# A change to a kernel

A Trainium2 kernel in Tile for eight cores. Each change is traced through the code before it is run; then its result is given, and at the end why.

## The inputs

From the reference program:

~~~python
kernel_name = 'mk_conv_preact_d2_conv_nchw512_2547f3'
~~~

The reference program's inputs, by name, type and shape, before any split over the cores:

~~~text
x: bfloat16 [4, 512, 64, 64]
L0_conv_norm_g: bfloat16 [512]
L0_conv_norm_b: bfloat16 [512]
L0_conv_in_proj_w: bfloat16 [512, 128]
L0_conv_conv_w: bfloat16 [256, 4]
L0_conv_conv_b: bfloat16 [256]
L0_conv_x_proj_w: bfloat16 [40, 256]
L0_conv_dt_proj_w: bfloat16 [256, 8]
L0_conv_dt_proj_b: bfloat16 [256]
L0_conv_A_log: bfloat16 [256, 16]
L0_conv_D_param: bfloat16 [256]
L0_conv_out_proj_w: bfloat16 [128, 256]
L0_conv_proj_w: bfloat16 [512, 512]
L0_conv_proj_b: bfloat16 [512]
L0_conv_skip_scale: bfloat16 [1]
L1_conv_w_qkv: bfloat16 [1536, 512]
L1_conv_b_qkv: bfloat16 [1536]
L1_conv_w_out: bfloat16 [512, 512]
L1_conv_b_out: bfloat16 [512]
~~~

## The kernel

This version passes the check below.

~~~python
import concourse.bass as bass
from concourse import mybir
F32 = mybir.dt.float32
BF = mybir.dt.bfloat16
A = mybir.AluOpType
AF = mybir.ActivationFunctionType
AX = mybir.AxisListType
GROUPS = [list(range(8))]
NB, L, BLK, NBLK, CH, NCH, CT, NS = 4, 4096, 1024, 4, 2048, 2, 256, 16
TT = BLK // 128
EXPSET = "natural_log_exp_and_others"
def input_shard_spec():
    return {}
def kernel(tc, ins, outs):
    with tc.manual_schedule(engines={mybir.EngineType.Activation}):
        _kernel(tc, ins, outs)
def _kernel(tc, ins, outs):
    nc = tc.nc
    from contextlib import ExitStack
    with ExitStack() as es:
        wp = es.enter_context(tc.tile_pool(name="wp", bufs=1))
        sp = es.enter_context(tc.tile_pool(name="sp", bufs=1))
        pp = es.enter_context(tc.psum_pool(name="pp", bufs=1))
        _body(tc, nc, ins, outs[0], wp, sp, pp)
def _body(tc, nc, ins, out, wp, sp, pp):
    v, s, g, t, sy = nc.vector, nc.scalar, nc.gpsimd, nc.tensor, nc.sync
    xv = ins["x"][:, :, :, :].rearrange("b c h w -> b c (h w)")
    ov = out[:, :, :, :].rearrange("b c h w -> b c (h w)")
    pid = sy.partition_id()
    hoff = (pid & 1) * 128
    ooff = 128 - hoff
    def W(shape, name, dt=BF):
        return wp.tile(shape, dt, name=name)
    def S(shape, name, bufs=1, dt=BF, tag=None):
        return sp.tile(shape, dt, name=name, tag=tag or name, bufs=bufs)
    def M():
        return pp.tile([128, 512], F32, name="m", tag="m", bufs=2)
    def MB():
        return pp.tile([128, 8, 128], BF, name="m", tag="m", bufs=2)
    def tok_load(b):
        xt = S([128, 4, NCH, CT], "xt", 2)
        for k in range(NCH):
            src = xv[b].rearrange("(ck p) l -> p ck l", p=128)
            sy.dma_start(out=xt[:, :, k, :], in_=src[:, :, bass.ds(pid * CT + k * CH, CT)])
        return xt
    xts = {0: tok_load(0)}
    def load(shape, name, src, dt=BF):
        tl = W(shape, name, dt)
        sy.dma_start(out=tl[:], in_=src)
        return tl
    inw = [
        load([128, 128], "inw0", ins["L0_conv_in_proj_w"][bass.ds(hoff, 128), :]),
        load([128, 128], "inw1", ins["L0_conv_in_proj_w"][bass.ds(ooff, 128), :]),
        load([128, 128], "inwz", ins["L0_conv_in_proj_w"][bass.ds(hoff + 256, 128), :]),
    ]
    offs = [hoff, ooff]
    cw = [load([128, 4], f"cw{i}", ins["L0_conv_conv_w"][bass.ds(o, 128), :]) for i, o in enumerate(offs)]
    def col(name, key, off):
        return load([128, 1], name, ins[key][bass.ds(off, 128)].unsqueeze(1))
    cb = [col(f"cb{i}", "L0_conv_conv_b", o) for i, o in enumerate(offs)]
    xp = [load([40, 128], f"xp{i}", ins["L0_conv_x_proj_w"][:, bass.ds(o, 128)]) for i, o in enumerate(offs)]
    dtw = load([128, 8], "dtw", ins["L0_conv_dt_proj_w"][bass.ds(hoff, 128), :])
    dtb = col("dtb", "L0_conv_dt_proj_b", hoff)
    alog = load([128, 16], "alog", ins["L0_conv_A_log"][bass.ds(hoff, 128), :])
    dpar = col("dpar", "L0_conv_D_param", hoff)
    def ch4(name, key):
        return load([128, 4], name, ins[key][:].rearrange("(k p) -> p k", p=128))
    ng = ch4("ng", "L0_conv_norm_g")
    nb = ch4("nb", "L0_conv_norm_b")
    pb = ch4("pb", "L0_conv_proj_b")
    bo = ch4("bo", "L1_conv_b_out")
    bv = load([128, 4], "bv", ins["L1_conv_b_qkv"][1024:1536].rearrange("(k p) -> p k", p=128))
    skb = load([128, 1], "skb", ins["L0_conv_skip_scale"][:].unsqueeze(0).broadcast_to([128, 1]))
    bqk = W([128, 1024], "bqk")
    g.memset(bqk[:], 0.0)
    sy.dma_start(out=bqk[0:1, :], in_=ins["L1_conv_b_qkv"][0:1024].unsqueeze(0))
    opw = load([128, 256], "opw", ins["L0_conv_out_proj_w"][:, :])
    def load_rows(key):
        src = ins[key][:, :].rearrange("(k p) c -> p k c", p=128)
        tl = S([128, src.shape[1], 512], "stg", tag="jc")
        sy.dma_start(out=tl[:], in_=src)
        return tl
    s.preload_act_table_set(EXPSET)
    idn = W([128, 128], "idn")
    g.memset(idn[:], 1.0)
    g.affine_select(idn[:], idn[:], pattern=[[-1, 128]], compare_op=A.is_equal, fill=0.0, base=0, channel_multiplier=1)
    ones = W([128, 128], "ones")
    g.memset(ones[:], 1.0 / 512)
    e0 = W([128, 128], "e0")
    g.memset(e0[:], 0.0)
    g.memset(e0[0:1, :], 1.0)
    gm = W([128, 128], "gm", F32)
    g.memset(gm[:], 1.0 / 128)
    gmv = gm[:].rearrange("p (a b) -> p a b", b=16)
    g.affine_select(gmv, gmv, pattern=[[-16, 8], [0, 16]], compare_op=A.is_ge, fill=0.0, base=0, channel_multiplier=1)
    g.affine_select(gmv, gmv, pattern=[[16, 8], [0, 16]], compare_op=A.is_ge, fill=0.0, base=15, channel_multiplier=-1)
    eps5 = W([128, 1], "eps5", F32)
    g.memset(eps5[:], 1e-5)
    one1 = W([128, 1], "one1", F32)
    g.memset(one1[:], 1.0)
    mt = W([128, 4, 128], "mt")
    g.memset(mt[:], 0.0)
    def f32col(name, src, n=1):
        tl = W([128, n], name, F32)
        v.tensor_copy(tl[:], src[:])
        return tl
    cwf = [f32col(f"cwf{i}", cw[i], 4) for i in range(2)]
    cbf = [f32col(f"cbf{i}", cb[i]) for i in range(2)]
    dtbf = f32col("dtbf", dtb)
    ngf, nbf = f32col("ngf", ng, 4), f32col("nbf", nb, 4)
    bof, bvf = f32col("bof", bo, 4), f32col("bvf", bv, 4)
    an = W([128, 16], "an", F32)
    s.activation(an[:], alog[:], AF.Exp)
    v.tensor_scalar(an[:], an[:], -1.0, None, A.mult)
    ddiag = W([128, 128], "ddiag")
    v.tensor_scalar(ddiag[:], idn[:], dpar[:, 0:1], None, A.mult)
    sdiag = W([128, 128], "sdiag")
    v.tensor_scalar(sdiag[:], idn[:], skb[:, 0:1], None, A.mult)
    wx, wc, xpt = [], [], []
    for hf in range(2):
        ws = S([128, 4, 128], f"ws{hf}", tag="ja" if hf else "jb")
        for j in range(4):
            v.tensor_scalar(ws[:, j, :], inw[hf][:], cwf[hf][:, j : j + 1], None, A.mult)
        ps = MB()
        for j in range(4):
            t.transpose(ps[:, j, :], ws[:, j, :], idn[:])
        tl = W([128, 4, 128], f"wx{hf}")
        v.tensor_copy(tl[:], ps[:, 0:4, :])
        wx.append(tl)
    ps = MB()
    t.transpose(ps[:, 0, :], inw[2][:], idn[:])
    for hf in range(2):
        t.transpose(ps[:, 1 + hf, 0:40], xp[hf][:], idn[0:40, 0:40])
    t.transpose(ps[0:8, 3, :], dtw[:], idn[:])
    wz = W([128, 128], "wz")
    v.tensor_copy(wz[:], ps[:, 0, :])
    for hf in range(2):
        tl = W([128, 32], f"xpt{hf}")
        v.tensor_copy(tl[:], ps[:, 1 + hf, 8:40])
        xpt.append(tl)
    dtwt = W([8, 128], "dtwt")
    v.tensor_copy(dtwt[:], ps[0:8, 3, :])
    ps = M()
    for hf in range(2):
        t.matmul(ps[:, hf * 128 : hf * 128 + 128], xp[hf][0:8, :], dtwt[:], start=True, stop=True)
    for hf in range(2):
        tl = W([128, 128], f"wc{hf}")
        v.tensor_copy(tl[:], ps[:, hf * 128 : hf * 128 + 128])
        wc.append(tl)
    opt = W([128, 2, 128], "opt")
    prt = W([128, 4, 512], "prt")
    qkt = W([128, 4, 1536], "qkt")
    wot = W([128, 4, 512], "wot")
    pbias = W([128, 4], "pbias", F32)
    def weights_job():
        ps = MB()
        for h in range(2):
            t.transpose(ps[:, h, :], opw[:, h * 128 : h * 128 + 128], idn[:])
        v.tensor_copy(opt[:], ps[:, 0:2, :])
        yield
        raw = S([128, 4, 512], "prraw", tag="ja")
        prw = load_rows("L0_conv_proj_w")
        for o2 in range(2):
            ps = MB()
            for o in range(2):
                for ck in range(4):
                    t.transpose(ps[:, o * 4 + ck, :], prw[:, o2 * 2 + o, ck * 128 : ck * 128 + 128], idn[:])
            for o in range(2):
                ot = o2 * 2 + o
                v.tensor_copy(raw[:, :, ot * 128 : ot * 128 + 128], ps[:, o * 4 : o * 4 + 4, :])
            yield
        psb = M()
        for ot in range(4):
            for ck in range(4):
                t.matmul(psb[:, ot : ot + 1], raw[:, ck, ot * 128 : ot * 128 + 128], nb[:, ck : ck + 1], start=ck == 0, stop=ck == 3)
        v.tensor_tensor(pbias[:], psb[:, 0:4], pb[:], A.add)
        yield
        gt = S([128, 4, 512], "prg", tag="jb")
        for ck in range(4):
            v.tensor_scalar(gt[:, ck, :], raw[:, ck, :], ngf[:, ck : ck + 1], None, A.mult)
        psw = M()
        for ck in range(4):
            t.matmul(psw[:], ones[:], gt[:, ck, :], start=ck == 0, stop=ck == 3)
        for ck in range(4):
            v.tensor_tensor(prt[:, ck, :], gt[:, ck, :], psw[:], A.subtract)
        yield
        qkw = load_rows("L1_conv_w_qkv")
        for o2 in range(6):
            ps = MB()
            for o in range(2):
                for ck in range(4):
                    t.transpose(ps[:, o * 4 + ck, :], qkw[:, o2 * 2 + o, ck * 128 : ck * 128 + 128], idn[:])
            for o in range(2):
                ot = o2 * 2 + o
                v.tensor_copy(qkt[:, :, ot * 128 : ot * 128 + 128], ps[:, o * 4 : o * 4 + 4, :])
            yield
        wow = load_rows("L1_conv_w_out")
        wo2 = S([128, 4, 512], "wo2", tag="ja")
        for o in range(4):
            g.tensor_copy(wo2[:, o, :].rearrange("q (h d) -> q h d", h=8), wow[:, o, :].rearrange("q (d h) -> q h d", h=8))
        for o2 in range(2):
            ps = MB()
            for o in range(2):
                for p in range(4):
                    t.transpose(ps[:, o * 4 + p, :], wo2[:, o2 * 2 + o, p * 128 : p * 128 + 128], idn[:])
            for o in range(2):
                ot = o2 * 2 + o
                v.tensor_copy(wot[:, :, ot * 128 : ot * 128 + 128], ps[:, o * 4 : o * 4 + 4, :])
            yield
    def gather(dst, src, pattern):
        with tc.collective(replica_groups=GROUPS, shared_outs=[dst], sems=1) as cc:
            inc = cc.remote_dma_broadcast_einops(dst, src, remote_sem=cc.sems[0], repeat=pattern)
            cc.wait_inc(cc.sems[0], inc, acquire=[dst])
    def alltoall(pairs, full):
        with tc.collective(replica_groups=GROUPS, shared_outs=[full], sems=1) as cc:
            inc = 0
            for dst, src in pairs:
                inc += cc.remote_dma_broadcast_einops(dst, src, remote_sem=cc.sems[0], rearrange="R p S i -> S p R i")
            cc.wait_inc(cc.sems[0], inc, acquire=[full])
    def group_stats(xt3, nm):
        st6 = S([128, 4, 6], "st6", 2, F32)
        for ck in range(4):
            v.bn_stats(st6[:, ck, :], xt3[:, ck, :])
        mv = S([128, 4, 2], "mv", 2, F32)
        for ck in range(4):
            v.bn_aggr(mv[:, ck, :], st6[:, ck, :])
        my = S([128, 4, 2], "my" + nm, 2, F32)
        sq = S([128, 4], "sq4", 2, F32)
        v.tensor_tensor(sq[:], mv[:, :, 0], mv[:, :, 0], A.mult)
        v.tensor_copy(my[:, :, 0], mv[:, :, 0])
        v.tensor_tensor(my[:, :, 1], sq[:], mv[:, :, 1], A.add)
        sg = S([128, 8, 8], "sg" + nm, 2, F32)
        gather(sg[:], my[:].rearrange("p a b -> p (a b)"), "R p f -> S p R f")
        yield
        ps = M()
        for r in range(8):
            t.matmul(ps[:, 0:8], gm[:], sg[:, r, :], start=r == 0, stop=r == 7)
        gs = S([128, 4, 2], "gs", 2, F32)
        v.tensor_copy(gs[:], ps[:, 0:8].rearrange("p (a b) -> p a b", b=2))
        ab = S([128, 2, 4], "ab" + nm, 2, F32)
        var = S([128, 4], "var4", 2, F32)
        v.tensor_tensor(var[:], gs[:, :, 0], gs[:, :, 0], A.mult)
        v.tensor_tensor(var[:], gs[:, :, 1], var[:], A.subtract)
        s.activation(var[:], var[:], AF.Ln, bias=eps5[:, 0:1])
        s.activation(ab[:, 0, :], var[:], AF.Exp, scale=-0.5)
        v.scalar_tensor_tensor(ab[:, 1, :], gs[:, :, 0], -1.0, ab[:, 0, :], A.mult, A.mult)
        yield ab
    xns, xncs = {}, {}
    def front(b):
        xt = xts[b]
        xt3 = xt[:].rearrange("p c k i -> p c (k i)")
        ab = None
        for r in group_stats(xt3, "x"):
            if r is None:
                yield
            else:
                ab = r
        xf = S([128, 4, 512], "xf", tag="ja")
        for ck in range(4):
            v.tensor_scalar(xf[:, ck, :], xt3[:, ck, :], ab[:, 0, ck : ck + 1], ab[:, 1, ck : ck + 1], A.mult, A.add)
        sq = S([128, 4, 512], "xsq", tag="jb")
        v.tensor_tensor(sq[:], xf[:], xf[:], A.mult)
        yield
        pm = M()
        for ck in range(4):
            t.matmul(pm[:], ones[:], xf[:, ck, :], start=ck == 0, stop=ck == 3)
        pe = M()
        for ck in range(4):
            t.matmul(pe[:], ones[:], sq[:, ck, :], start=ck == 0, stop=ck == 3)
        mb = S([128, 512], "mb")
        v.tensor_copy(mb[:], pm[:])
        var = S([128, 512], "varx", 1, F32)
        s.activation(var[:], pm[:], AF.Square)
        v.tensor_tensor(var[:], pe[:], var[:], A.subtract)
        yield
        s.activation(var[:], var[:], AF.Ln, bias=eps5[:, 0:1])
        rs = S([128, 512], "rs")
        s.activation(rs[:], var[:], AF.Exp, scale=-0.5)
        v.tensor_tensor(xf[:], xf[:], mb[:].unsqueeze(1).broadcast_to([128, 4, 512]), A.subtract)
        yield
        v.tensor_tensor(xf[:], xf[:], rs[:].unsqueeze(1).broadcast_to([128, 4, 512]), A.mult)
        xd = S([128, 4, 2, 512], "xd", tag="jc")
        xn = S([128, 4, 512], "xn", 2)
        for ck in range(4):
            v.tensor_scalar(xn[:, ck, :], xf[:, ck, :], ngf[:, ck : ck + 1], nbf[:, ck : ck + 1], A.mult, A.add)
        for d in range(2):
            v.tensor_copy(xd[:, :, d, :], xn[:])
        xns[b] = xn
        yield
        xnc = S([128, 3 + L], "xnc", 2)
        v.memset(xnc[:, 0:3], 0.0)
        dst = xnc[:, 3 : 3 + L].rearrange("p (k r i) -> p k r i", k=NCH, r=8)
        src = xd[:].rearrange("p c d (k i) -> p k (c d) i", k=NCH)
        alltoall([(dst[:, k], src[:, k]) for k in range(NCH)], xnc[:])
        xncs[b] = xnc
        if b + 1 < NB:
            xts[b + 1] = tok_load(b + 1)
        yield
    preps = {}
    def prep(b, k):
        xnc = xncs[b]
        xc = [S([128, BLK], f"xc{i}", 2 - i) for i in range(2)]
        zs = S([128, BLK], "zs", 2)
        for hf in range(2):
            for q in range(2):
                ps = M()
                o = k * BLK + q * 512
                for j in range(4):
                    t.matmul(ps[:], wx[hf][:, j, :], xnc[:, o + j : o + j + 512], start=j == 0, stop=j == 3)
                s.activation(xc[hf][:, q * 512 : q * 512 + 512], ps[:], AF.Silu, bias=cbf[hf][:, 0:1])
        for q in range(2):
            ps = M()
            o = k * BLK + q * 512 + 3
            t.matmul(ps[:], wz[:], xnc[:, o : o + 512], start=True, stop=True)
            s.activation(zs[:, q * 512 : q * 512 + 512], ps[:], AF.Silu)
        s.preload_act_table_set(EXPSET)
        yield
        dt = S([128, BLK], "dt", 2, F32)
        dtx = S([128, BLK], "dtx")
        for q in range(2):
            sl = slice(q * 512, q * 512 + 512)
            ps = M()
            for hf in range(2):
                t.matmul(ps[:], wc[hf][:], xc[hf][:, sl], start=hf == 0, stop=hf == 1)
            e = S([128, 512], "spe", 1, F32)
            s.activation(e[:], ps[:], AF.Exp, bias=dtbf[:, 0:1])
            v.tensor_scalar(e[:], e[:], 1e13, None, A.min)
            s.activation(e[:], e[:], AF.Ln, bias=one1[:, 0:1])
            v.scalar_tensor_tensor(dt[:, sl], ps[:], dtbf[:, 0:1], e[:], A.add, A.max)
            g.tensor_tensor(dtx[:, sl], dt[:, sl], xc[0][:, sl], A.mult)
            yield
        ps = M()
        for j in range(TT):
            for hf in range(2):
                t.matmul(ps[:, j * 32 : j * 32 + 32], xc[hf][:, j * 128 : j * 128 + 128], xpt[hf][:], start=hf == 0, stop=hf == 1)
        bct = S([128, TT, 32], "bct", 2)
        s.activation(bct[:], ps[:, 0 : TT * 32].rearrange("p (a b) -> p a b", b=32), AF.Copy)
        yield
        ps = MB()
        for j in range(TT):
            t.transpose(ps[:, j, :], dtx[:, j * 128 : j * 128 + 128], idn[:])
        dtxt = S([128, TT, 128], "dtxt", 2)
        s.activation(dtxt[:], ps[:], AF.Copy)
        preps[b, k] = (xc[0], zs, dt, dtxt, bct)
        yield
    hall = W([128, NS, BLK], "hall")
    das, dgs, ys, ygs = {}, {}, {}, {}
    steps = [(b, k, n) for b in range(NB) for k in range(NBLK) for n in range(NS)]
    def do_exp(i):
        b, k, n = steps[i]
        da = S([128, BLK], "da", 4, F32)
        s.activation(da[:], preps[b, k][2][:], AF.Exp, scale=an[:, n : n + 1])
        das[i] = da
    def do_diag(i):
        b, k, n = steps[i]
        bct = preps[b, k][4]
        dg = S([128, 2, TT, 128], "dg", 3)
        for c in range(2):
            o = dg[:, c, :, :]
            src = bct[:, :, c * 16 + n].unsqueeze(2).broadcast_to([128, TT, 128])
            g.affine_select(o, src, pattern=[[0, TT], [-1, 128]], compare_op=A.is_equal, fill=0.0, base=0, channel_multiplier=1)
        dgs[i] = dg
    def do_scan(i):
        b, k, n = steps[i]
        dtxt = preps[b, k][3]
        dg, da = dgs[i], das.pop(i)
        for q in range(2):
            u = pp.tile([128, 512], F32, name="u", tag="u", bufs=3)
            for j in range(4):
                t.matmul(u[:, j * 128 : j * 128 + 128], dtxt[:, q * 4 + j, :], dg[:, 0, q * 4 + j, :], start=True, stop=True)
            if q == 1:
                init = hall[:, n, 511:512]
            elif k > 0:
                init = hall[:, n, BLK - 1 : BLK]
            else:
                init = 0.0
            sl = slice(q * 512, q * 512 + 512)
            v.tensor_tensor_scan(hall[:, n, sl], da[:, sl], u[:], init, A.mult, A.add)
    def do_out(i):
        b, k, n = steps[i]
        xc, zs = preps[b, k][0], preps[b, k][1]
        if n == 0:
            ys[b, k] = [pp.tile([128, 512], F32, name="y", tag="y", bufs=2) for _ in range(2)]
            for q in range(2):
                t.matmul(ys[b, k][q][:], ddiag[:], xc[:, q * 512 : q * 512 + 512], start=True, stop=False, skip_group_check=True)
        y = ys[b, k]
        hp = pp.tile([128, TT, 128], BF, name="hp", tag="hp", bufs=1)
        for j in range(TT):
            t.transpose(hp[:, j, :], hall[:, n, j * 128 : j * 128 + 128], idn[:])
        ht = S([128, TT, 128], "ht", 2)
        s.activation(ht[:], hp[:], AF.Copy)
        dg = dgs.pop(i)
        for j in range(TT):
            t.matmul(y[j // 4][:, (j % 4) * 128 : (j % 4) * 128 + 128], ht[:, j, :], dg[:, 1, j, :], start=False, stop=n == NS - 1, skip_group_check=True)
        if n == NS - 1:
            if k % 2 == 0:
                ygs[b, k // 2] = S([128, CH], "yg", 1)
            yg = ygs[b, k // 2]
            for q in range(2):
                o = (k % 2) * BLK + q * 512
                v.tensor_tensor(yg[:, o : o + 512], y[q][:], zs[:, q * 512 : q * 512 + 512], A.mult)
            if k % 2 == 1:
                jobs.append(post1(b, k // 2))
    x1s = {}
    obs = [nc.dram_tensor(f"ob{b}", [8, 128, 2048], BF) for b in range(NB)]
    def post1(b, k):
        ya = S([128, 8, CT], "ya", 1)
        alltoall([(ya[:], ygs[b, k][:].rearrange("p (r i) -> p r i", r=8))], ya[:])
        yield
        xd, xt = xns[b], xts[b]
        if k == 0:
            x1s[b] = S([128, 4, NCH, CT], "x1", 1)
        x1 = x1s[b]
        ym = S([128, 4, CT], "ym", 1)
        for c2 in range(2):
            ps = M()
            for cc in range(2):
                c = c2 * 2 + cc
                o = ps[:, cc * CT : cc * CT + CT]
                for h in range(2):
                    t.matmul(o, opt[:, h, :], ya[:, c * 2 + h, :], start=h == 0, stop=False)
                t.matmul(o, sdiag[:], xd[:, c, k * CT : k * CT + CT], start=False, stop=True)
            s.activation(ym[:, c2 * 2 : c2 * 2 + 2, :], ps[:].rearrange("p (a b) -> p a b", a=2), AF.Copy)
            yield
        sq = S([128, 4, CT], "ysq", 1)
        v.tensor_tensor(sq[:], ym[:], ym[:], A.mult)
        ps = M()
        for z, src in enumerate((ym, sq)):
            for c in range(4):
                t.matmul(ps[:, z * CT : z * CT + CT], ones[:], src[:, c, :], start=c == 0, stop=c == 3)
        var = S([128, CT], "vary", 1, F32)
        s.activation(var[:], ps[:, 0:CT], AF.Square)
        v.tensor_tensor(var[:], ps[:, CT : 2 * CT], var[:], A.subtract)
        yield
        s.activation(var[:], var[:], AF.Ln, bias=eps5[:, 0:1])
        s.activation(var[:], var[:], AF.Exp, scale=-0.5)
        for o2 in range(2):
            ps = M()
            for oo in range(2):
                ot = o2 * 2 + oo
                for ck in range(4):
                    t.matmul(ps[:, oo * CT : oo * CT + CT], prt[:, ck, ot * 128 : ot * 128 + 128], ym[:, ck, :], start=ck == 0, stop=ck == 3)
            tm = S([128, 2, CT], "tm", 1, F32)
            v.tensor_tensor(tm[:], ps[:].rearrange("p (a b) -> p a b", a=2), var[:].unsqueeze(1).broadcast_to([128, 2, CT]), A.mult)
            for oo in range(2):
                ot = o2 * 2 + oo
                v.scalar_tensor_tensor(x1[:, ot, k, :], tm[:, oo, :], pbias[:, ot : ot + 1], xt[:, ot, k, :], A.add, A.add)
            yield
        if k == NCH - 1:
            jobs.append(post2(b))
    def post2(b):
        x13 = x1s[b][:].rearrange("p c k i -> p c (k i)")
        ab = None
        for r in group_stats(x13, "y"):
            if r is None:
                yield
            else:
                ab = r
        xg = S([128, 4, 512], "xg", tag="ja")
        for ck in range(4):
            v.tensor_scalar(xg[:, ck, :], x13[:, ck, :], ab[:, 0, ck : ck + 1], ab[:, 1, ck : ck + 1], A.mult, A.add)
        yield
        qk = S([128, 4, 1024], "qk", tag="jc")
        for tt in range(4):
            for hf in range(2):
                ps = M()
                for ck in range(4):
                    t.matmul(ps[:], xg[:, ck, tt * 128 : tt * 128 + 128], qkt[:, ck, hf * 512 : hf * 512 + 512], start=ck == 0, stop=False)
                t.matmul(ps[:], e0[:], bqk[:, hf * 512 : hf * 512 + 512], start=False, stop=True)
                s.activation(qk[:, tt, hf * 512 : hf * 512 + 512], ps[:], AF.Relu)
                yield
        ps = M()
        for p in range(4):
            for tt in range(4):
                t.matmul(ps[:, p * 128 : p * 128 + 128], qk[:, tt, p * 128 : p * 128 + 128], qk[:, tt, 512 + p * 128 : 512 + p * 128 + 128], start=tt == 0, stop=tt == 3)
        kq = S([128, 4, 64], "kq", 2)
        psv = ps[:].rearrange("p (a b) -> p a b", a=4)
        v.tensor_copy(kq[0:64], psv[0:64, :, 0:64])
        v.tensor_copy(kq[64:128], psv[64:128, :, 64:128])
        kg = S([128, 8, 256], "kg", tag="je")
        gather(kg[:], kq[:].rearrange("p a b -> p (a b)"), "R p f -> S p R f")
        yield
        vt = S([128, 4, 512], "vt", tag="jb")
        for p in range(4):
            ps = M()
            for ck in range(4):
                t.matmul(ps[:], qkt[:, ck, 1024 + p * 128 : 1024 + p * 128 + 128], xg[:, ck, :], start=ck == 0, stop=ck == 3)
            s.activation(vt[:, p, :], ps[:], AF.Identity, bias=bvf[:, p : p + 1])
            yield
        ps = M()
        for r in range(8):
            t.matmul(ps[:, 0:256], idn[:], kg[:, r, :], start=r == 0, stop=r == 7)
        psv = ps[:, 0:256].rearrange("p (a b) -> p a b", a=4)
        n4 = S([128, 4], "n4", 2, F32)
        v.reduce_sum(n4[:], psv, axis=AX.X)
        v.tensor_scalar(n4[:], n4[:], 1e-6, None, A.add)
        v.reciprocal(n4[:], n4[:])
        for hh in range(2):
            q = slice(hh * 64, hh * 64 + 64)
            v.tensor_tensor(mt[q, :, hh * 64 : hh * 64 + 64], psv[q], n4[q].unsqueeze(2).broadcast_to([64, 4, 64]), A.mult)
        yield
        gw = S([128, 4, 512], "gw", tag="jd")
        for p in range(4):
            ps = M()
            t.matmul(ps[:], mt[:, p, :], wot[:, p, :], start=True, stop=True)
            s.activation(gw[:, p, :], ps[:], AF.Copy)
            if p % 2:
                yield
        fin = S([128, 4, 512], "fin", tag="je")
        for ot in range(4):
            ps = M()
            for p in range(4):
                t.matmul(ps[:], gw[:, p, ot * 128 : ot * 128 + 128], vt[:, p, :], start=p == 0, stop=p == 3)
            v.scalar_tensor_tensor(fin[:, ot, :], ps[:], bof[:, ot : ot + 1], x13[:, ot, :], A.add, A.add)
            yield
        ob = obs[b]
        gather(ob[:, :, :], fin[:].rearrange("p a b -> p (a b)"), "R p f -> S R p f")
        yield
        for r in range(8):
            for k in range(NCH):
                o = k * CH + r * CT
                dst = ov[b].rearrange("(ck p) l -> p ck l", p=128)[:, :, o : o + CT]
                src = ob[r, :, :].rearrange("p (c k i) -> p c k i", c=4, k=NCH)[:, :, k, :]
                sy.dma_start(out=dst, in_=src)
        yield
    jobs = [weights_job()]
    pjobs = []
    def advance(lst, n):
        while n > 0 and lst:
            try:
                next(lst[0])
                n -= 1
            except StopIteration:
                lst.pop(0)
    def drain(gen):
        for _ in gen:
            pass
    drain(front(0))
    drain(prep(0, 0))
    LA, LD = 3, 2
    N = len(steps)
    for i in range(min(LA, N)):
        do_exp(i)
    for i in range(min(LD, N)):
        do_diag(i)
    for i in range(N + 1):
        if i < N:
            b, k, n = steps[i]
            if n == 0:
                if k < NBLK - 1:
                    pjobs.append(prep(b, k + 1))
                elif b + 1 < NB:
                    pjobs.append(prep(b + 1, 0))
                if k == 1 and b + 1 < NB:
                    jobs.append(front(b + 1))
            if n >= 2:
                advance(pjobs, 1)
            if n == NS - LA - 1:
                advance(pjobs, 100)
            if i + LD < N:
                do_diag(i + LD)
            do_scan(i)
        if i > 0:
            do_out(i - 1)
        if i + LA < N:
            do_exp(i + LA)
        advance(jobs, 1 if len(jobs) < 2 else 2)
    while jobs:
        advance(jobs, 1)
~~~

## The check

Each version is built for the chip and then run in the instruction-level simulator with its race detector on. The run must end, and the outputs must be finite and agree with the reference within bounds. A version can fail by a data race, a semaphore race, a deadlock, NaN or inf, wrong values, a read of memory that it has not written, or a refusal by the build. The simulator fills memory that was never written with NaN and refuses most reads of bytes that still belong to an earlier tile. Tile gives a tile its slot at its first write; tiles of one tag take their slots in the order in which the code first writes them, while other ready work may be reordered; a deadlock over slots is found when the kernel is built. The race detector takes semaphore waits and drains, with what follows from them, as order. Queue order serves between TensorE's matmuls and transposes, except in the row-tile case below; on another engine it does not order a compute instruction's write after an earlier compute instruction's read, whatever the distance. It also counts as data races, when nothing orders them, two engines on one PSUM bank and 32-partition quadrant, reads included; two matmuls from different row tiles of one tiling mode into one bank and quadrant; and two Pool instructions in which different Q7 cores both read or both write the same 16 partitions, the cores being counted from each operand's start partition. A wait on an engine's compute instruction covers its earlier compute instructions. Most reads of SBUF or PSUM bytes last written under another tensor's name are refused, padding included.

## Change 1, to the kernel above

~~~diff
--- before.py
+++ after.py
@@ -75,10 +75,10 @@
     g.memset(bqk[:], 0.0)
     sy.dma_start(out=bqk[0:1, :], in_=ins["L1_conv_b_qkv"][0:1024].unsqueeze(0))
     opw = load([128, 256], "opw", ins["L0_conv_out_proj_w"][:, :])
-    def load_rows(key):
+    def load_rows(key, k0=0, n=4):
         src = ins[key][:, :].rearrange("(k p) c -> p k c", p=128)
-        tl = S([128, src.shape[1], 512], "stg", tag="jc")
-        sy.dma_start(out=tl[:], in_=src)
+        tl = S([128, n, 512], "stg", tag="jc")
+        sy.dma_start(out=tl[:], in_=src[:, k0 : k0 + n, :])
         return tl
     s.preload_act_table_set(EXPSET)
     idn = W([128, 128], "idn")
@@ -184,12 +184,13 @@
         for ck in range(4):
             v.tensor_tensor(prt[:, ck, :], gt[:, ck, :], psw[:], A.subtract)
         yield
-        qkw = load_rows("L1_conv_w_qkv")
         for o2 in range(6):
+            if o2 % 2 == 0:
+                qkw = load_rows("L1_conv_w_qkv", o2 * 2, 4)
             ps = MB()
             for o in range(2):
                 for ck in range(4):
-                    t.transpose(ps[:, o * 4 + ck, :], qkw[:, o2 * 2 + o, ck * 128 : ck * 128 + 128], idn[:])
+                    t.transpose(ps[:, o * 4 + ck, :], qkw[:, (o2 % 2) * 2 + o, ck * 128 : ck * 128 + 128], idn[:])
             for o in range(2):
                 ot = o2 * 2 + o
                 v.tensor_copy(qkt[:, :, ot * 128 : ot * 128 + 128], ps[:, o * 4 : o * 4 + 4, :])
@@ -333,8 +334,8 @@
         for j in range(TT):
             for hf in range(2):
                 t.matmul(ps[:, j * 32 : j * 32 + 32], xc[hf][:, j * 128 : j * 128 + 128], xpt[hf][:], start=hf == 0, stop=hf == 1)
-        bct = S([128, TT, 32], "bct", 2)
-        s.activation(bct[:], ps[:, 0 : TT * 32].rearrange("p (a b) -> p a b", b=32), AF.Copy)
+        bct = S([128, NS, 2, TT], "bct", 2)
+        s.activation(bct[:], ps[:, 0 : TT * 32].rearrange("p (j c n) -> p n c j", c=2, n=NS), AF.Copy)
         yield
         ps = MB()
         for j in range(TT):
@@ -344,38 +345,36 @@
         preps[b, k] = (xc[0], zs, dt, dtxt, bct)
         yield
     hall = W([128, NS, BLK], "hall")
+    carry = [W([128, NS], f"carry{i}") for i in range(2)]
     das, dgs, ys, ygs = {}, {}, {}, {}
     steps = [(b, k, n) for b in range(NB) for k in range(NBLK) for n in range(NS)]
     def do_exp(i):
         b, k, n = steps[i]
-        da = S([128, BLK], "da", 4, F32)
+        da = S([128, BLK], "da", 5, F32)
         s.activation(da[:], preps[b, k][2][:], AF.Exp, scale=an[:, n : n + 1])
         das[i] = da
     def do_diag(i):
         b, k, n = steps[i]
         bct = preps[b, k][4]
-        dg = S([128, 2, TT, 128], "dg", 3)
-        for c in range(2):
-            o = dg[:, c, :, :]
-            src = bct[:, :, c * 16 + n].unsqueeze(2).broadcast_to([128, TT, 128])
-            g.affine_select(o, src, pattern=[[0, TT], [-1, 128]], compare_op=A.is_equal, fill=0.0, base=0, channel_multiplier=1)
-        dgs[i] = dg
+        if n % 2:
+            return
+        dg = S([128, 2, 2, TT, 128], "dg", 2)
+        g.affine_select(
+            dg[:].rearrange("p n c j t -> p (n c j) t"),
+            bct[:, n : n + 2].rearrange("p n c j -> p (n c j)").unsqueeze(2).broadcast_to([128, 4 * TT, 128]),
+            pattern=[[0, 4 * TT], [-1, 128]], compare_op=A.is_equal, fill=0.0, base=0, channel_multiplier=1)
+        dgs[i], dgs[i + 1] = dg[:, 0], dg[:, 1]
     def do_scan(i):
         b, k, n = steps[i]
         dtxt = preps[b, k][3]
         dg, da = dgs[i], das.pop(i)
-        for q in range(2):
-            u = pp.tile([128, 512], F32, name="u", tag="u", bufs=3)
-            for j in range(4):
-                t.matmul(u[:, j * 128 : j * 128 + 128], dtxt[:, q * 4 + j, :], dg[:, 0, q * 4 + j, :], start=True, stop=True)
-            if q == 1:
-                init = hall[:, n, 511:512]
-            elif k > 0:
-                init = hall[:, n, BLK - 1 : BLK]
-            else:
-                init = 0.0
-            sl = slice(q * 512, q * 512 + 512)
-            v.tensor_tensor_scan(hall[:, n, sl], da[:, sl], u[:], init, A.mult, A.add)
+        u = pp.tile([128, BLK], F32, name="u", tag="u", bufs=2)
+        for j in range(TT):
+            t.matmul(u[:, j * 128 : j * 128 + 128], dtxt[:, j, :], dg[:, 0, j, :], start=True, stop=True)
+        cr = carry[(b * NBLK + k) % 2][:, n : n + 1]
+        v.tensor_tensor_scan(hall[:, n, :], da[:], u[:], cr if k > 0 else 0.0, A.mult, A.add)
+        if k < NBLK - 1:
+            g.tensor_copy(carry[(b * NBLK + k + 1) % 2][:, n : n + 1], hall[:, n, BLK - 1 : BLK])
     def do_out(i):
         b, k, n = steps[i]
         xc, zs = preps[b, k][0], preps[b, k][1]
@@ -384,7 +383,7 @@
             for q in range(2):
                 t.matmul(ys[b, k][q][:], ddiag[:], xc[:, q * 512 : q * 512 + 512], start=True, stop=False, skip_group_check=True)
         y = ys[b, k]
-        hp = pp.tile([128, TT, 128], BF, name="hp", tag="hp", bufs=1)
+        hp = pp.tile([128, TT, 128], BF, name="hp", tag="m", bufs=2)
         for j in range(TT):
             t.transpose(hp[:, j, :], hall[:, n, j * 128 : j * 128 + 128], idn[:])
         ht = S([128, TT, 128], "ht", 2)
@@ -537,7 +536,7 @@
             pass
     drain(front(0))
     drain(prep(0, 0))
-    LA, LD = 3, 2
+    LA, LD = 4, 2
     N = len(steps)
     for i in range(min(LA, N)):
         do_exp(i)
~~~

### Trace

1. Hunks in diff order.
- `load_rows(key, k0=0, n=4)`: tile `stg`, tag `jc`, one slot, always [128,4,512] BF.
- `weights_job`: the qkv weight arrives in three loads of four row chunks; index `(o2 % 2) * 2 + o`.
- `bct`: shape [128,NS,2,TT], with the evacuation's PSUM view permuted.
- `carry`: two new [128,16] BF tiles.
- `da`: 5 slots instead of 4.
- `dg`: [128,2,2,TT,128], 2 slots instead of 3, one `affine_select` per two steps.
- `do_scan`: `u` is [128,1024] F32 with 2 slots, one scan per step, carry copied on Pool.
- `hp`: moves from its own tag to `m`, 2 slots.
- `LA`: 3 becomes 4.

2. Weight loads. For o2=0 the load takes chunks 0..3, for o2=2 chunks 4..7, for o2=4 chunks 8..11. At o2=3 the indices are 2 and 3 of chunks 4..7, so rows 6 and 7, as before. The other two callers have 512-row weights, so n=4 covers them. Tag `jc` has one slot: load 2 waits for the transposes of load 1, which depend only on PSUM `m` and `idn`. The index arithmetic is right, and no wait closes on itself.

3. `bct`. The PSUM column is j*32 + c*16 + n. The view `"p (j c n) -> p n c j"` gives out[n,c,j] that column. The old source `bct[:, :, c*16+n]` held the same value. Output [16,2,8] matches the view.

4. `do_diag`. `bct[:, n:n+2]` flattens to 32 contiguous values in (n c j) order, and `dg` flattens to 32 rows of 128. The predicate is p - t == 0 for each row, so every row is a diagonal of its value. Then `dg[:, 0]` and `dg[:, 1]` belong to steps i and i+1. The start calls do_diag(0) and do_diag(1); the second returns at once. Trip 0 builds steps 2 and 3, trip 1 nothing, trip 14 builds the next block's n=0 and 1. Operands are SBUF only, legal for Pool.

5. Can two `dg` slots deadlock? At trip 2, pair (4,5) wants the slot of pair (0,1), whose last reader is do_out(1), traced later in that trip. That reader needs scan(1), `hp`, and the ACT copy to `ht`. None needs pair (4,5), and do_scan(2) uses pair (2,3). ACT is kept in program order: before that copy stand only `prep` and earlier work, whose Pool input `dtx` is traced before the new `affine_select`. The reader can therefore run first and free the slot.

6. Carry. Block (b,k) writes `carry[(b*4+k+1)%2]` and block k+1 reads that index. For k=0 the init is 0.0. Reading 0 from unwritten `carry` does not occur: k=1 reads index 1, written by k=0. `hall[:, n, BLK-1]` is copied before the next block overwrites it; both are tile accesses, so the write-after-read gets a semaphore. The value is bf16 from `hall`, as the old init was. One scan over 1024 continues in fp32 where the old one rounded at column 511, a harmless difference.

7. PSUM. `u` takes 4 KiB per slot, 2 banks, times 2 slots = 4 banks. `y` takes 2 and `m` takes 2, total 8. Formerly 3+2+1+2 = 8. Each 128-column matmul stays inside one bank: j=0..3 in the first, j=4..7 in the second. The scan has one PSUM tensor input, within VectorE's limit.

8. `hp` in tag `m`. Could a job hold both `m` slots across a do_out? In `front`, `pm` and `pe` are both live, but their readers, ending in `v.tensor_tensor(var[:], pe[:], var[:], A.subtract)`, come before the yield. `prep`, `post1` and `post2` also read each `ps` before yielding. So `hp` always finds a slot that earlier work frees.

9. `LA`=4. After scan(i) the live `da` are i+1..i+4, so five slots suffice. At n=12 do_exp wants the next block's `dt`; `n == NS - LA - 1` drains `prep` at n=11. The entry in `preps` exists by then.

10. SBUF growth: `da` +4096, `dg` 3*4096 to 2*8192 = +4096, `jc` falls from 12*512*2 = 12288 to 8192 (`xd`, `qk`), `carry` +64. Net +4160 bytes per partition. The total must be formed, with tiles rounded to 32 bytes.

11. Pool `wp`:
- Loaded weights, columns, `bqk`, `opw`: 4288.
- `idn`, `ones`, `e0`, `gm`, `eps5`, `one1`, `mt`: 2368, sum 6656.
- F32 columns and `an`: 352, sum 7008.
- `ddiag`, `sdiag`, `wx`, `wz`, `xpt`, `dtwt`, `wc`: 3712, sum 10720.
- `opt` 512, `prt` 4096, `qkt` 12288, `wot` 4096, `pbias` 32, `hall` 32768, `carry` 64: sum 64576.

12. Pool `sp`:
- `xt` 8192, `jc` 8192, `ja` 4096, `jb` 4096: 24576.
- Group statistics tiles: 1728, sum 26304.
- `mb`, `varx`, `rs`: 4096; `xn` 8192; `xnc` 2*8224 = 16448: sum 55040.
- `xc0` 4096, `xc1` 2048, `zs` 4096, `dt` 8192: sum 73472.
- `dtx` 2048, `spe` 2048, `bct` 1024, `dtxt` 4096: sum 82688.
- `da` 20480, `dg` 16384: sum 119552.
- `ht`, `yg`, `ya`, `x1`, 4096 each: sum 135936.
- `ym`, `ysq`, `vary`, `tm`: 7168, sum 143104.
- `n4` 64, `kq` 1024, `je` 4096, `jd` 4096: sum 152384.

13. Together 64576 + 152384 = 216960 bytes. The Trainium skill's SBUF page gives 224 KiB per partition less 16 KiB for DMA descriptors, about 208 KiB or 212992 bytes. The version before stands at 216960 - 4160 = 212800, 192 bytes inside that limit, which agrees with its building. The changed version stands 3968 bytes over. Halving no tag or sharing any other slot is visible in the diff that would offset this.

14. Weighing. Indices, carries, PSUM banks and slot order close. The one open fault is space: `da` with five slots and `dg` at 16 KiB add 8 KiB, and the smaller `jc` gives back only 4 KiB. It would be met at slot allocation in the build, on every schedule, before anything runs. The remaining uncertainty is the exact usable figure, which the page gives as approximate. The forecast is a refusal for lack of SBUF space.

Verdict before the run: the build refuses it (chance of passing: 30 in 100).

### Result

The version was refused by the build.

~~~text
ValueError: Not enough space for pool "sp" with 148.8125 kb per partition, max_allocated=0 in MemoryType.SB. There was 144.78125 kb per partition left
Pool allocated at kernel.py:30
~~~

## Trying a fix

Steps 12 and 13 found it: `sp` needs 148.8125 kb, step 12's 152384 bytes, against 144.78125 kb (148256 bytes) left. The shortfall is 4128 bytes, not 3968. Undoing the fifth `da` frees only 4096, so tiles of jobs that never overlap must share slots: `gw` and `ysq`.

~~~diff
--- before.py
+++ after.py
@@ -422,5 +422,5 @@
             s.activation(ym[:, c2 * 2 : c2 * 2 + 2, :], ps[:].rearrange("p (a b) -> p a b", a=2), AF.Copy)
             yield
-        sq = S([128, 4, CT], "ysq", 1)
+        sq = S([128, 4, CT], "ysq", tag="jb")
         v.tensor_tensor(sq[:], ym[:], ym[:], A.mult)
         ps = M()
@@ -499,5 +499,5 @@
             v.tensor_tensor(mt[q, :, hh * 64 : hh * 64 + 64], psv[q], n4[q].unsqueeze(2).broadcast_to([64, 4, 64]), A.mult)
         yield
-        gw = S([128, 4, 512], "gw", tag="jd")
+        gw = S([128, 4, 512], "gw", tag="ja")
         for p in range(4):
             ps = M()
~~~

Dropping tag `jd` frees 4096 bytes and tag `ysq` 2048, so `sp` falls to 146240 bytes, 2016 below the room left. `advance` runs only `lst[0]`, so jobs never interleave; `gw` is written after the `vt` matmuls, the last readers of `xg`, and `ysq` finds `jb` released by earlier jobs. Neither wait closes on later work. What remains is a fault that the refusal hid, in the paired `dg` slots, `hp` in tag `m`, or the carries; steps 5 to 8 make that unlikely. Chance of passing: 83 in 100.

The patched version passed the check.

The run confirms that the space fits and that paired `dg`, `hp` in `m` and the carries pass, though not on a chip. The patch cures the fault and keeps the whole change. It gives up overlap: `xf` of the next `front` waits for the readers of `gw`, and `ysq` for those of `jb`. "must share slots" is too strong, and `gw` shares with `xg` of its own job. `tm` in `jc` was another place.

## Why change 1 failed

The build fixes the rule: `sp` must fit in what `wp` leaves of a partition, with every tag counted at slots times its largest tile. Before the change `sp` had 148320 bytes for 148288, a margin of 32. The change adds 4096 bytes to `sp` and 64 to `wp`, which less that margin gives the 4128. `carry` by itself, 64 bytes in `wp`, would have overrun it.

On a chip. The build refuses this version, so no program exists and nothing reaches a chip.

The trace in hindsight. Steps 10 to 13 decided it: the sum for `sp` equals the message to the byte, and 64576 for `wp` recounts correctly.

Step 13 is false in its limit and the two margins drawn from it. "212992 bytes": the message gives 64576 + 148256 = 212832, 160 fewer; what holds those 160 is not printed, and the skill page says only about 208 KiB. "3968 bytes over": 4128. "192 bytes inside": 32.

The result settles the doubt about the usable figure. The checks on indices, carries, banks and slot waits lay past the refusal; the patched version, which keeps those lines, ran them and passed.

To carry over. When a change adds tiles or slots, or enlarges tiles, in a kernel that nearly fills SBUF, add up every pool in padded bytes, with each shared tag at its largest tile, and count a passing version's margin as possibly only tens of bytes.
